# A change to a kernel

A Trainium2 kernel in Tile for eight cores. Each change is traced through the code before it is run; then its result is given, and at the end why.

## The inputs

From the reference program:

~~~python
kernel_name = 'mk_seq_postln_d1_jaxref_r8_f10af3'
~~~

The reference program's inputs, by name, type and shape, before any split over the cores:

~~~text
L0_attn_x: bfloat16 [4, 512, 128]
L0_attn_W_qkv: bfloat16 [384, 128]
L0_attn_W_out: bfloat16 [128, 128]
L0_ffn_gate_w: bfloat16 [64, 128]
L0_ffn_gate_bias: bfloat16 [64]
L0_ffn_Wg: bfloat16 [64, 88, 128]
L0_ffn_Wu: bfloat16 [64, 88, 128]
L0_ffn_Wd: bfloat16 [64, 128, 88]
L0_ffn_Sg: bfloat16 [176, 128]
L0_ffn_Su: bfloat16 [176, 128]
L0_ffn_Sd: bfloat16 [128, 176]
~~~

## The kernel

This version passes the check below.

~~~python
import numpy as np
import ml_dtypes
import concourse.bass as bass
from concourse import mybir
F32 = mybir.dt.float32
BF = mybir.dt.bfloat16
F16 = mybir.dt.float16
ACT = mybir.ActivationFunctionType
ALU = mybir.AluOpType
CORES = ("core_a", "core_b", "hbm")
SC = 0.0625
DEN_MIN = 1e-6 * (8.0 ** 0.5) * SC
def input_shard_spec():
    return {
        "L0_attn_x": (("core_a", "core_b"), None, None),
        "L0_ffn_Wg": (CORES, None, None),
        "L0_ffn_Wu": (CORES, None, None),
        "L0_ffn_Wd": (CORES, None, None),
        "L0_ffn_Sg": (CORES, None),
        "L0_ffn_Su": (CORES, None),
        "L0_ffn_Sd": (None, CORES),
    }
def _tables():
    p = np.arange(128)
    causal = (p[:, None] <= p[None, :]) * SC
    head = (p[:, None] // 8 == np.arange(16)[None, :]) * SC
    blk = np.repeat(head[:, :, None], 9, axis=2).reshape(128, 144)
    jm = (p[:, None] // 8 % 4 == np.arange(4)[None, :]).astype(np.float32)
    fl = np.tile(np.array([[0.0, 1.0]], np.float32), (128, 1))
    c32 = np.concatenate([jm, fl], axis=1).astype(np.float32)
    tab = np.concatenate([causal.astype(np.float16), blk.astype(np.float16),
                          np.ascontiguousarray(c32).view(np.float16)], axis=1)
    e2 = np.zeros((4, 32, 2, 128))
    for k in range(2):
        for r in range(120):
            e2[:, 8 * k + r % 8, k, r] = 1.0
        e2[:, 16, k, 120:] = 1.0
    return np.ascontiguousarray(tab), e2.reshape(128, 256).astype(ml_dtypes.bfloat16)
def kernel(tc, ins, outs):
    nc = tc.nc
    PE, DVE, ACTE, POOL, SP = nc.tensor, nc.vector, nc.scalar, nc.gpsimd, nc.sync
    ins = {k: v[tuple(slice(None) for _ in v.shape)] for k, v in ins.items()}
    out = outs[0][:, :, :]
    tab_np, e2_np = _tables()
    tab_d = nc.inline_tensor(tab_np, "ctab")
    e2_d = nc.inline_tensor(e2_np, "e2tab")
    x_d = ins["L0_attn_x"]
    from contextlib import ExitStack
    with ExitStack() as es:
        cst = es.enter_context(tc.sbuf_pool(name="cst", bufs=1))
        wk = es.enter_context(tc.sbuf_pool(name="wk", bufs=1))
        rot = es.enter_context(tc.sbuf_pool(name="rot", bufs=6))
        ps = es.enter_context(tc.psum_pool(name="ps", bufs=8))
        def bank(dt=F32):
            return ps.tile([128, 512 if dt == F32 else 1024], dt, name="bank", tag="bank")
        wA = wk.tile([128, 8, 768], BF, name="wA")
        wB = wk.tile([128, 8, 768], BF, name="wB")
        wD = wk.tile([128, 8, 768], BF, name="wD")
        every = [wk.tile([32, 8, 256], BF, name=f"every{h}") for h in range(4)]
        cc = es.enter_context(tc.collective(replica_groups=[list(range(8))],
                                            shared_outs=[wA[:], wD[:], wB[:], *(e[:] for e in every)], sems=7))
        es.enter_context(tc.manual_schedule())
        def send(k, dst, src):
            n = cc.remote_dma_broadcast_einops(dst[:], src, remote_sem=cc.sems[k], repeat="R p f -> S p R f")
            cc.wait_inc(cc.sems[k], n, acquire=[dst[:]])
        xs = wk.tile([128, 4, 128], BF, name="xs")
        wq = wk.tile([128, 3, 128], BF, name="wq")
        natG = wk.tile([128, 768], BF, name="natG")
        natU = wk.tile([128, 768], BF, name="natU")
        natD = wk.tile([128, 768], BF, name="natD")
        tab = cst.tile([128, 284], F16, name="tab")
        wo = wk.tile([128, 128], BF, name="wo")
        gw = wk.tile([64, 128], BF, name="gw")
        gbias = cst.tile([128, 64], BF, name="gbias")
        e2 = cst.tile([128, 2, 128], BF, name="e2")
        SP.dma_start(out=xs[:], in_=x_d[0].rearrange("(p c) e -> p c e", p=128))
        ACTE.dma_start(out=wq[:], in_=ins["L0_attn_W_qkv"].rearrange("(o s) e -> o s e", o=128))
        warm = cst.tile([128, 256], BF, name="warm")
        inv = cst.tile([128, 128], BF, name="inv")
        DVE.memset(inv[:], 1.0 / 128.0)
        DVE.memset(warm[:], 1.0)
        DVE.memset(natG[96:128, :], 0.0)
        DVE.memset(natU[96:128, :], 0.0)
        DVE.memset(natD[:], 0.0)
        gu = []
        for nat, w, s in ((natG, "L0_ffn_Wg", "L0_ffn_Sg"), (natU, "L0_ffn_Wu", "L0_ffn_Su")):
            W = ins[w].rearrange("e i h -> e (i h)")
            S = ins[s].rearrange("i h -> (i h)")
            gu.append([(nat[0:112, :], W[:, 0:14 * 768].rearrange("e (i f) -> i e f", i=14)),
                       (nat[112:120, 0:512], W[:, 14 * 768:88 * 128]),
                       (nat[120:123, :], S[0:3 * 768].rearrange("(r f) -> r f", r=3)),
                       (nat[123:124, 0:512], S[3 * 768:22 * 128].rearrange("(r f) -> r f", r=1))])
        def ld(eng, w, k):
            eng.dma_start(out=gu[w][k][0], in_=gu[w][k][1])
        ACTE.dma_start(out=tab[:], in_=tab_d[:, :])
        ACTE.preload_act_table(ACT.Exp)
        ld(SP, 0, 0)
        ld(SP, 1, 0)
        for k in (1, 2, 3):
            ld(SP, 0, k)
            ld(SP, 1, k)
        nD = natD[:].rearrange("h (e i) -> h e i", e=8)
        SP.dma_start(out=nD[:, :, 0:88], in_=ins["L0_ffn_Wd"].rearrange("e h i -> h e i"))
        SP.dma_start(out=nD[:, 0:3, 90:96], in_=ins["L0_ffn_Sd"][:, 0:18].rearrange("h (r t) -> h r t", t=6))
        SP.dma_start(out=nD[:, 3, 90:94], in_=ins["L0_ffn_Sd"][:, 18:22])
        SP.dma_start(out=wo[:], in_=ins["L0_attn_W_out"])
        SP.dma_start(out=gw[:], in_=ins["L0_ffn_gate_w"])
        SP.dma_start(out=gbias[:], in_=ins["L0_ffn_gate_bias"].partition_broadcast(128))
        SP.dma_start(out=e2[:], in_=e2_d[:, :].rearrange("p (k r) -> p k r", k=2))
        idb = cst.tile([128, 128], BF, name="idb")
        idh = cst.tile([128, 128], F16, name="idh")
        idf = cst.tile([128, 128], F32, name="idf")
        neg = cst.tile([128, 128], BF, name="neg")
        def ident(t):
            POOL.memset(t[:], 0.0)
            POOL.affine_select(out=t[:], in_=t[:], compare_op=ALU.not_equal, fill=1.0,
                               base=0, pattern=[[-1, 128]], channel_multiplier=1)
        ident(idb)
        POOL.memset(neg[:], 0.0)
        POOL.affine_select(out=neg[:], in_=neg[:], compare_op=ALU.is_ge, fill=-1.0e30,
                           base=0, pattern=[[1, 128]], channel_multiplier=-1)
        POOL.tensor_copy(idh[:], idb[:])
        ident(idf)
        mone = cst.tile([128, 1], F32, name="mone")
        V = wk.tile([128, 4, 16, 9], F16, name="V")
        DVE.memset(mone[:], -1.0)
        eps = cst.tile([128, 1], F32, name="eps")
        DVE.memset(eps[:], 1e-5)
        DVE.memset(V[:, :, :, 8:9], 1.0)
        half_dv = DVE.partition_id() % 2
        pF = bank()
        def fill(k, w=128):
            for _ in range(k):
                PE.matmul(pF[:, 0:w], lhsT=warm[:, 0:128], rhs=warm[:, 0:w], start=True, stop=True)
        fill(1, 256)
        pq = bank()
        pk = bank()
        for t in (pq, pk):
            PE.matmul(t[:, 0:256], lhsT=inv[:], rhs=warm[:, 0:256], start=True, stop=False)
        pkvs = {}
        for g in (1, 0):
            pkvs[g] = bank()
            PE.matmul(pkvs[g][:].rearrange("p (c s d) -> p c s d", c=2, s=2)[:, :, 0, :], lhsT=inv[:],
                      rhs=warm[:, 0:256].rearrange("p (c d) -> p c d", c=2), start=True, stop=False,
                      skip_group_check=True)
        fill(4)
        wqT = wk.tile([128, 384], BF, name="wqT")
        xo = wk.tile([128, 256], BF, name="xo")
        xp = wk.tile([128, 256], BF, name="xp")
        pb = bank(BF)
        for c in range(4):
            PE.transpose(pb[:, c * 128:(c + 1) * 128], xs[:, c, :], idb[:])
        pbt = pb[:, 0:512].rearrange("p (c t) -> p t c", c=4)
        DVE.tensor_copy(xo[:].rearrange("p (t c) -> p t c", c=4), pbt[:, bass.ds(half_dv * 64, 64), :])
        DVE.tensor_copy(xp[:].rearrange("p (t c) -> p t c", c=4), pbt[:, 0:64, :])
        pb = bank(BF)
        for c in range(3):
            PE.transpose(pb[:, c * 128:(c + 1) * 128], wq[:, c, :], idb[:])
        ACTE.copy(wqT[:].rearrange("p (o s) -> p o s", s=3), pb[:, 0:384].rearrange("p (s o) -> p o s", s=3))
        fill(5)
        PE.matmul(pq[:, 0:256], lhsT=wqT[:, 0:128], rhs=xo[:], start=False, stop=True)
        PE.matmul(pk[:, 0:256], lhsT=wqT[:, 128:256], rhs=xo[:], start=False, stop=True)
        for g in (1, 0):
            for c in range(2):
                lt = (xp, xo)[g][:, c * 128:(c + 1) * 128]
                PE.matmul(pkvs[g][:, c * 256:(c + 1) * 256], lhsT=lt, rhs=wqT[:, 128:384], start=False,
                          stop=(c == 1), skip_group_check=True)
        mines = [wk.tile([128, 768], BF, name=f"mine{k}") for k in range(3)]
        natP = wk.tile([128, 6, 128], BF, name="natP")
        def wtrans(h, ks=range(6), pb=None):
            pb = pb or bank(BF)
            for k in ks:
                if h == 1:
                    src = natP[:, k, :]
                else:
                    t = k % 3 + 3 * (h // 2)
                    src = (natG, natU)[k // 3][:, t * 128:(t + 1) * 128]
                PE.transpose(pb[:, k * 128:(k + 1) * 128], src, idb[:])
            return pb
        neg4 = neg[:].unsqueeze(1).to_broadcast([128, 4, 128])
        sbanks = {}
        def premask(c, r):
            pa = bank()
            PE.matmul(pa[:].rearrange("p (j l) -> p j l", j=4), lhsT=idb[:], rhs=neg4, start=True, stop=False)
            sbanks[c, r] = pa
        premask(0, 1)
        premask(0, 3)
        premask(0, 0)
        pA = wtrans(0)
        flag = cst.tile([128, 1], F32, name="flag")
        smask = cst.tile([128, 288], F16, name="smask")
        jm = tab[:, 272:280].bitcast(F32)
        fl = tab[:, 280:284].bitcast(F32)
        DVE.tensor_copy(flag[:], fl[:, bass.ds(half_dv, 1)])
        DVE.tensor_scalar(smask[:, 0:144], tab[:, 128:272], flag[:], None, op0=ALU.mult)
        DVE.tensor_copy(smask[:, 144:288], tab[:, 128:272])
        qT = wk.tile([128, 256], F16, name="qT")
        kT = wk.tile([128, 256], F16, name="kT")
        eq = wk.tile([128, 256], F32, name="eq")
        ek = wk.tile([128, 256], F32, name="ek")
        qx = wk.tile([128, 4, 256], F16, name="qx")
        Ks = {g: wk.tile([128, 2, 128], F16, name=f"K{g}") for g in range(2)}
        eks = {g: wk.tile([128, 2, 128], F32, name=f"ek{g}") for g in range(2)}
        pvs = {g: pkvs[g][:].rearrange("p (c s d) -> p c s d", c=2, s=2) for g in range(2)}
        ACTE.activation(eq[:], pq[:, 0:256], ACT.Exp, bias=mone[:])
        ACTE.activation(ek[:], pk[:, 0:256], ACT.Exp, bias=mone[:])
        for g in (1, 0):
            ACTE.activation(eks[g][:], pvs[g][:, :, 0, :], ACT.Exp, bias=mone[:])
            ACTE.copy(V[:, 2 * g:2 * g + 2, :, 0:8], pvs[g][:, :, 1, :].rearrange("p c (h d) -> p c h d", h=16))
        DVE.scalar_tensor_tensor(qT[:], eq[:], 1.0, pq[:, 0:256], op0=ALU.min, op1=ALU.max)
        for j in range(4):
            DVE.tensor_scalar(qx[:, j, :], qT[:], jm[:, j:j + 1], None, op0=ALU.mult)
        DVE.scalar_tensor_tensor(kT[:], ek[:], 1.0, pk[:, 0:256], op0=ALU.min, op1=ALU.max)
        for g in (1, 0):
            DVE.scalar_tensor_tensor(Ks[g][:], eks[g][:], 1.0, pvs[g][:, :, 0, :], op0=ALU.min, op1=ALU.max)
        ACTE.copy(mines[0][:], pA[:, 0:768])
        att = [wk.tile([128, 4, 4, 128], F16, name=f"att{c}") for c in range(2)]
        causal4 = tab[:, 0:128].unsqueeze(1).to_broadcast([128, 4, 128])
        def scores(c):
            pas = {}
            for r in range(4):
                on_act = (c, r) in sbanks
                pas[r] = sbanks[c, r] if on_act else bank()
                PE.matmul(pas[r][:].rearrange("p (j l) -> p j l", j=4),
                          lhsT=kT[32 * r:32 * r + 32, c * 128:(c + 1) * 128],
                          rhs=qx[32 * r:32 * r + 32, :, c * 128:(c + 1) * 128], start=not on_act, stop=True)
            return pas
        def mask(c, r, pas):
            pa3 = pas[r][:].rearrange("p (j l) -> p j l", j=4)
            if (c, r) in sbanks:
                ACTE.activation(att[c][:, r], pa3, ACT.Relu, scale=SC)
            else:
                DVE.tensor_tensor(att[c][:, r], pa3, causal4, op=ALU.mult)
        for a in (0, 3):
            POOL.tensor_copy(natP[:, a:a + 3, :].rearrange("h t (i e) -> h t i e", e=8),
                             natD[:].rearrange("h (e i t) -> h t i e", e=8, t=6)[:, a:a + 3])
        fill(3)
        pa0 = scores(0)
        for r in (1, 3, 0, 2):
            mask(0, r, pa0)
        send(0, wA, mines[0][:])
        pS = bank()
        Vf = V[:].rearrange("p c h d -> p c (h d)")
        PE.matmul(pS[:, 0:144], lhsT=Ks[0][:, 0, :], rhs=Vf[:, 0, :], start=True, stop=False, skip_group_check=True)
        PE.matmul(pS[:, 0:144], lhsT=Ks[0][:, 1, :], rhs=Vf[:, 1, :], start=False, stop=False, skip_group_check=True)
        PE.matmul(pS[:, 144:288], lhsT=Ks[1][:, 0, :], rhs=Vf[:, 2, :], start=False, stop=True, skip_group_check=True)
        S = wk.tile([128, 288], F16, name="S")
        DVE.tensor_tensor(S[:], pS[:, 0:288], smask[:], op=ALU.mult)
        fill(4)
        premask(1, 1)
        premask(1, 3)
        premask(1, 0)
        pa1 = scores(1)
        for r in (1, 3, 0, 2):
            mask(1, r, pa1)
        def numer(c):
            pn = bank()
            po = pn[:, 0:144]
            qc = qT[:, c * 128:(c + 1) * 128]
            PE.matmul(po, lhsT=qc, rhs=S[:, 0:144], start=True, stop=False, skip_group_check=True)
            if c == 1:
                PE.matmul(po, lhsT=qc, rhs=S[:, 144:288], start=False, stop=False, skip_group_check=True)
            heads(c, pn, (1, 3, 2))
            return pn, po.rearrange("p (h d) -> p h d", d=9)
        def heads(c, pn, rs):
            for r in rs:
                for h in range(4 * r, 4 * r + 4):
                    PE.matmul(pn[:, h * 9:(h + 1) * 9], lhsT=att[c][:, r, h % 4, :], rhs=V[:, 2 + c, h, :],
                              start=False, stop=(h == 3), skip_group_check=True)
        rden = wk.tile([128, 2, 16], F32, name="rden")
        ao = wk.tile([128, 2, 128], F16, name="ao")
        aoT = wk.tile([128, 2, 128], F16, name="aoT")
        woT = wk.tile([128, 128], F16, name="woT")
        gwT = wk.tile([128, 64], BF, name="gwT")
        x1 = wk.tile([128, 2, 128], F32, name="x1")
        xb = wk.tile([128, 256], F16, name="xb")
        rw = wk.tile([128, 2, 4, 32], BF, name="rw")
        POOL.memset(rw[:], 0.0)
        POOL.memset(rw[:, :, :, 16:17], 1.0)
        mhalf = cst.tile([128, 2], F32, name="mhalf")
        POOL.memset(mhalf[:], -0.5)
        def norm_steps(c, pn):
            return (lambda: DVE.tensor_scalar(rden[:, c], pn[:, :, 8], DEN_MIN, None, op0=ALU.max),
                    lambda: DVE.reciprocal(rden[:, c], rden[:, c]),
                    lambda: DVE.tensor_tensor(ao[:, c].rearrange("p (h d) -> p h d", d=8), pn[:, :, 0:8],
                                              rden[:, c].unsqueeze(2).to_broadcast([128, 16, 8]), op=ALU.mult))
        def ao_transposed(c):
            pt = pns[c][:, 160:224].bitcast(F16)
            PE.transpose(pt, ao[:, c, :], idh[:])
            DVE.tensor_copy(aoT[:, c], pt)
        def out_proj(c):
            py = pns[c][:, 256:384]
            PE.matmul(py, lhsT=xo[:, c * 128:(c + 1) * 128], rhs=idb[:], start=True, stop=False,
                      skip_group_check=True)
            PE.matmul(py, lhsT=aoT[:, c], rhs=woT[:], start=False, stop=True, skip_group_check=True)
            return py
        def ln_steps(y, nm, dst):
            st = wk.tile([128, 6], F32, name=nm + "st")
            mv = wk.tile([128, 2], F32, name=nm + "mv")
            rs = wk.tile([128, 1], F32, name=nm + "rs")
            return (lambda: DVE.bn_stats(st[:], y),
                    lambda: DVE.bn_aggr(mv[:], st[:]),
                    lambda: DVE.tensor_scalar(rs[:], mv[:, 1:2], 1e-5, None, op0=ALU.add),
                    lambda: POOL.tensor_tensor(rs[:], rs[:], mhalf[:, 0:1], op=ALU.pow),
                    lambda: DVE.tensor_scalar(dst, y, mv[:, 0:1], rs[:], op0=ALU.subtract, op1=ALU.mult))
        xl = wk.tile([128, 256], F16, name="xl")
        pfs = {}
        def x1_transposed(c):
            pfs[c] = pns[c][:, 384:512]
            PE.transpose(pfs[c], x1[:, c, :], idf[:])
        def x1_high(c):
            ACTE.copy(xb[:, c * 128:(c + 1) * 128], pfs[c])
        def x1_low(c):
            cv = slice(c * 128, (c + 1) * 128)
            DVE.tensor_tensor(xl[:, cv], pfs[c], xb[:, cv], op=ALU.subtract)
        pns = {}
        pns[0], pn = numer(0)
        heads(0, pns[0], (0,))
        for f in norm_steps(0, pn):
            f()
        gb2 = cst.tile([128, 64], F32, name="gb2")
        DVE.tensor_scalar(gb2[:], gbias[:], 0.5, None, op0=ALU.add)
        pB = wtrans(2)
        PE.transpose(pB[:, 768:896], wo[:], idb[:])
        PE.transpose(pB[:, 896:960], gw[:], idb[0:64, 0:64])
        ACTE.copy(woT[:], pB[:, 768:896])
        ACTE.copy(mines[2][:], pB[:, 0:768])
        send(2, wB, mines[2][:])
        ACTE.copy(gwT[:], pB[:, 896:960])
        pns[1], pn = numer(1)
        ao_transposed(0)
        heads(1, pns[1], (0,))
        pD = wtrans(1)
        ACTE.copy(mines[1][:], pD[:, 0:768])
        ACTE.preload_act_table(ACT.Silu)
        n1 = norm_steps(1, pn)
        py0 = out_proj(0)
        l0 = ln_steps(py0, "n1a", x1[:, 0, :])
        n1[0]()
        n1[1]()
        l0[0]()
        n1[2]()
        l0[1]()
        l0[2]()
        l0[3]()
        fill(3)
        ao_transposed(1)
        l0[4]()
        fill(3)
        py1 = out_proj(1)
        l1 = ln_steps(py1, "n1b", x1[:, 1, :])
        fill(5)
        x1_transposed(0)
        x1_high(0)
        send(1, wD, mines[1][:])
        tiles = [(c, t) for t in range(6) for c in range(8)]
        msq = [wk.tile([128, 4, 256], BF, name=f"ms{q}") for q in range(12)]
        ums = {}
        rwx = wk.tile([128, 8, 256], BF, name="rwx")
        pbs = {}
        CQ = 4
        def half(i):
            q, k = divmod(i, 2)
            if q < CQ:
                return msq[q][:, :, k * 128:(k + 1) * 128]
            return msq[q][:, 2 * k:2 * k + 2, :]
        def flat(i, t):
            return t.rearrange("p (k t) -> p k t", k=4 if i < 2 * CQ else 2)
        def up(i, w):
            pb = pbs["gu"[w], i] = bank()
            q, h = divmod(i, 2)
            if q < CQ:
                todo = [(k, xb[:, h * 128:(h + 1) * 128]) for k in range(4)]
            else:
                todo = [(2 * h + k, xb[:]) for k in range(2)]
            width = 512 // len(todo)
            for j, (k, xr) in enumerate(todo):
                c, t = tiles[4 * q + k]
                W = (wA, wB)[t // 3][:].rearrange("p c (w t r) -> p c w t r", w=2, t=3)
                PE.matmul(pb[:, j * width:(j + 1) * width], lhsT=W[:, c, w, t % 3, :], rhs=xr, start=True, stop=True)
        def silu(i):
            ACTE.activation(half(i), flat(i, pbs["g", i][:]), ACT.Silu)
        def uout(i):
            ums[i] = wk.tile([128, 512], BF, name=f"u{i}")
            ACTE.copy(ums[i][:], pbs["u", i][:])
        def mul(i):
            u = ums[i] if i in ums else pbs["u", i]
            (POOL if KIND[i] == "P" else DVE).tensor_tensor(half(i), half(i), flat(i, u[:]), op=ALU.mult)
        def weigh(q, part, eng):
            c0 = tiles[4 * q][0]
            if part is None:
                v, w = msq[q][:], rwx[:, c0:c0 + 4, :]
            elif q < CQ:
                v, w = half(2 * q + part), rwx[:, c0:c0 + 4, part * 128:(part + 1) * 128]
            else:
                v, w = half(2 * q + part), rwx[:, c0 + 2 * part:c0 + 2 * part + 2, :]
            eng.tensor_tensor(v, v, w, op=ALU.mult)
        def down(i, last):
            for b in range(2):
                for k in range(2):
                    c, t = tiles[2 * i + k]
                    hv = msq[i // 2][:, 2 * (i % 2) + k, :].rearrange("p (t b) -> p b t", b=2)
                    PE.matmul(pbs["O"][:, b * 128:(b + 1) * 128], lhsT=hv[:, b, :],
                              rhs=wD[:, c, t * 128:(t + 1) * 128], start=False,
                              stop=(last and k == 1), skip_group_check=True)
        sc = wk.tile([128, 2, 64], F32, name="sc")
        th = wk.tile([128, 2, 64], F32, name="th")
        sf = wk.tile([128, 2, 64], F32, name="sf")
        m8 = wk.tile([128, 16, 8], F32, name="m8")
        gs = wk.tile([128, 2, 8], F32, name="gs")
        g8 = wk.tile([128, 2, 8], F32, name="g8")
        gr = wk.tile([128, 2, 8], F32, name="gr")
        mk = wk.tile([128, 2, 64], F32, name="mk")
        t8 = wk.tile([128, 2, 8], F32, name="t8")
        tr = wk.tile([128, 2, 64], F32, name="tr")
        sel = wk.tile([128, 2, 64], F32, name="sel")
        ws = wk.tile([128, 2], F32, name="ws")
        rwT = wk.tile([128, 256], BF, name="rwT")
        sfg = sf[:].rearrange("p c (g e) -> p (c g) e", e=8)
        def r_router(c):
            cv = slice(c * 128, (c + 1) * 128)
            for x in (xb, xl):
                PE.matmul(pns[c][:, 0:64], lhsT=x[:, cv], rhs=gwT[:], start=(x is xb), stop=(x is xl),
                          skip_group_check=True)
        def r_tanh(c):
            ACTE.activation(th[:, c, :], pns[c][:, 0:64], ACT.Tanh, scale=0.5)
        def r_resid():
            pbs["O"] = bank()
            for b in range(2):
                PE.matmul(pbs["O"][:, b * 128:(b + 1) * 128], lhsT=xb[:].rearrange("p (t b) -> p b t", b=2)[:, b, :],
                          rhs=idh[:], start=(b == 0), stop=False, skip_group_check=True)
        def r0(c):
            DVE.scalar_tensor_tensor(sf[:, c, :], th[:, c, :], 0.5, gb2[:], op0=ALU.mult, op1=ALU.add)
        def r_sc():
            POOL.tensor_scalar(sc[:], th[:], 0.5, 0.5, op0=ALU.mult, op1=ALU.add)
        def r1(c):
            for g in range(8 * c, 8 * c + 8):
                DVE.max(out=m8[:, g, :], in_=sfg[:, g, :])
        def r2():
            DVE.tensor_tensor(gs[:].rearrange("p c g -> p (c g)"), m8[:, :, 0], m8[:, :, 1], op=ALU.add)
        def r3():
            for c in range(2):
                DVE.max(out=g8[:, c, :], in_=gs[:, c, :])
        def r4():
            DVE.memset(g8[:, :, 4:8], -3.0e38)
            for c in range(2):
                DVE.match_replace(out=gr[:, c, :], in_to_replace=g8[:, c, :], in_values=gs[:, c, :],
                                  imm_value=-1.0e38)
        def r5():
            DVE.scalar_tensor_tensor(mk[:].rearrange("p c (g e) -> p (c g) e", e=8),
                                     gr[:].rearrange("p c g -> p (c g)").unsqueeze(2).to_broadcast([128, 16, 8]),
                                     -1.0e38, sfg, op0=ALU.is_equal, op1=ALU.mult)
        def r6():
            for c in range(2):
                DVE.max(out=t8[:, c, :], in_=mk[:, c, :])
        def r7():
            for c in range(2):
                DVE.match_replace(out=tr[:, c, :], in_to_replace=t8[:, c, :], in_values=mk[:, c, :],
                                  imm_value=-1.0e38)
        def r8():
            for c in range(2):
                DVE.scalar_tensor_tensor(sel[:, c, :], tr[:, c, :], -1.0e38, sc[:, c, :], op0=ALU.is_equal,
                                         op1=ALU.mult, accum_out=ws[:, c:c + 1])
        def r9():
            DVE.tensor_scalar(ws[:], ws[:], 1e-20, None, op0=ALU.add)
        def r10():
            DVE.reciprocal(ws[:], ws[:])
        def r11():
            for c in range(2):
                DVE.tensor_scalar(rw[:, c, :, 0:16], sel[:, c, :].rearrange("p (r j) -> p r j", r=4), ws[:, c:c + 1], 2.5, op0=ALU.mult, op1=ALU.mult)
        def r12():
            pbs["rw"] = bank(BF)
            for c in range(2):
                PE.transpose(pbs["rw"][:, c * 128:(c + 1) * 128], rw[:, c].rearrange("p r j -> p (r j)"), idb[:])
        def r12b():
            DVE.tensor_copy(rwT[:], pbs["rw"][:, 0:256])
        def expand():
            for q in range(4):
                pbs[q] = bank()
            for k in range(2):
                for q in range(4):
                    PE.matmul(pbs[q][:, k * 256:(k + 1) * 256], lhsT=e2[32 * q:32 * q + 32, k, :],
                              rhs=rwT[32 * q:32 * q + 32, :], start=True, stop=True)
        def expand_out(q):
            (ACTE.copy if EXPAND_ON[q] == "A" else DVE.tensor_copy)(
                rwx[:, 2 * q:2 * q + 2, :].rearrange("p c t -> p (c t)"), pbs[q][:])
        KIND = "XPXPPXXXXXXXXDPPDDDDPXDP"
        WEIGH = "NNDMSDNNSDSS"
        EXPAND_ON = "DAAA"
        ORDER = """
bn1 ag1 ep1 g4 xl0 pw1 g6 s4 lg0 g2 ap1 u0 th0 s6 g0 sf0 pf1 ra s2 u6 u4 xb1 u2 m6 s0
u3 u1 v4 xl1 m0 lg1 v1 m4 m2 th1 g1 v3 g5 sf1 s1 g14 rb sc g7 s14 g8 m1 g10 r2 s7 u7 r3
g11 r4 s10 m7 s5 r5 s11 r6 u10 g13 s8 r7 g12 m10 s13 g9 u8 r8 s12 u15 r9 m8 s9 g3 u5 v15
u14 r10 m5 u9 s3 u12 r11 g15 v14 u20 m3 m9 tp s15 u17 rwT u11 v20 m12 g22 m14 v17 m11 e0
s22 u21 x0 x1 m15 u19 g19 x2 h4a u18 g21 h4b x3 h6a resid d8 h2 g18 s21 d9 h1b v18 g23 m21
d5 h1a v19 d12 d4 h0b s19 g17 h10b g20 h3b s18 h5 d3 d21 s20 d2 m18 s17 d11 m19 h7a g16
h7b s23 u16 m17 u22 s16 d15 h9 m20 u13 v16 d14 h3a u23 v13 h8b d18 h0a d19 m16 v23 d17
h10a v22 d6 h8a d7 m13 d20 m23 d16 m22 d0 h6b d1 h11a d10 d13 h11b d22 d23
        """.split()
        steps = dict(sc=r_sc, r2=r2, r3=r3, r4=r4, r5=r5, r6=r6, r7=r7,
                     r8=r8, r9=r9, r10=r10, r11=r11, tp=r12, rwT=r12b, resid=r_resid, e0=expand,
                     bn1=l1[0], ag1=l1[1], ep1=l1[2], pw1=l1[3], ap1=l1[4], pf1=lambda: x1_transposed(1),
                     xb1=lambda: x1_high(1), xl0=lambda: x1_low(0), xl1=lambda: x1_low(1))
        for c in range(2):
            for nm, f in (("lg", r_router), ("th", r_tanh), ("sf", r0), ("r", r1)):
                steps[f"{nm}{'ab'[c] if nm == 'r' else c}"] = lambda f=f, c=c: f(c)
        last_down = [s for s in ORDER if s[0] == "d"][-1]
        for s in ORDER:
            if s in steps:
                steps[s]()
                continue
            k, v = s[0], int(s[1:].rstrip("ab"))
            if k == "F":
                fill(v)
            elif k in "gu":
                up(v, "gu".index(k))
            elif k == "s":
                silu(v)
            elif k == "v":
                uout(v)
            elif k == "m":
                mul(v)
            elif k == "x":
                expand_out(v)
            elif k == "h":
                w = WEIGH[v]
                if s[-1] in "ab":
                    h = "ab".index(s[-1])
                    weigh(v, h, POOL if (w, h) in (("N", 0), ("M", 1)) else DVE)
                else:
                    weigh(v, None, POOL if w == "P" else DVE)
            else:
                down(v, s == last_down)
        fin = wk.tile([128, 2, 128], BF, name="fin")
        yo = [pbs["O"][:, 0:128], pbs["O"][:, 128:256]]
        st = wk.tile([128, 2, 6], F32, name="n2st")
        mv = wk.tile([128, 2, 2], F32, name="n2mv")
        sd = wk.tile([128, 2], F32, name="n2sd")
        ACTE.preload_act_table(ACT.Sqrt)
        for c in range(2):
            DVE.bn_stats(st[:, c, :], yo[c])
        for c in range(2):
            DVE.bn_aggr(mv[:, c, :], st[:, c, :])
        ACTE.activation(sd[:], mv[:, :, 1], ACT.Sqrt, bias=eps[:])
        DVE.reciprocal(sd[:], sd[:])
        for c in range(2):
            DVE.tensor_scalar(fin[:, c, :], yo[c], mv[:, c, 0:1], sd[:, c:c + 1], op0=ALU.subtract, op1=ALU.mult)
        fv = fin[:].rearrange("p c e -> p (c e)")
        of = out.rearrange("b t e -> (b t) e").rearrange("(r p b) e -> p r (b e)", r=8, b=2)
        for h in range(4):
            hp = slice(32 * h, 32 * h + 32)
            send(3 + h, every[h], fv[hp])
            (ACTE if h % 2 else SP).dma_start(out=of[hp], in_=every[h][:])
~~~

## The check

Each version is built for the chip and then run in the instruction-level simulator with its race detector on. The run must end, and the outputs must be finite and agree with the reference within bounds. A version can fail by a data race, a semaphore race, a deadlock, NaN or inf, wrong values, a read of memory that it has not written, or a refusal by the build. The simulator fills memory that was never written with NaN and refuses most reads of bytes that still belong to an earlier tile. Tile gives a tile its slot at its first write; tiles of one tag take their slots in the order in which the code first writes them, while other ready work may be reordered; a deadlock over slots is found when the kernel is built.

## Change 1, to the kernel above

~~~diff
--- before.py
+++ after.py
@@ -484,18 +484,18 @@
         def expand_out(q):
             (ACTE.copy if EXPAND_ON[q] == "A" else DVE.tensor_copy)(
                 rwx[:, 2 * q:2 * q + 2, :].rearrange("p c t -> p (c t)"), pbs[q][:])
-        KIND = "XPXPPXXXXXXXXDPPDDDDPXDP"
-        WEIGH = "NNDMSDNNSDSS"
-        EXPAND_ON = "DAAA"
+        KIND = "XXXPXPPXXXXXXPPPXXXXXXXX"
+        WEIGH = "NDDDDMNSMDMS"
+        EXPAND_ON = "AAAA"
         ORDER = """
-bn1 ag1 ep1 g4 xl0 pw1 g6 s4 lg0 g2 ap1 u0 th0 s6 g0 sf0 pf1 ra s2 u6 u4 xb1 u2 m6 s0
-u3 u1 v4 xl1 m0 lg1 v1 m4 m2 th1 g1 v3 g5 sf1 s1 g14 rb sc g7 s14 g8 m1 g10 r2 s7 u7 r3
-g11 r4 s10 m7 s5 r5 s11 r6 u10 g13 s8 r7 g12 m10 s13 g9 u8 r8 s12 u15 r9 m8 s9 g3 u5 v15
-u14 r10 m5 u9 s3 u12 r11 g15 v14 u20 m3 m9 tp s15 u17 rwT u11 v20 m12 g22 m14 v17 m11 e0
-s22 u21 x0 x1 m15 u19 g19 x2 h4a u18 g21 h4b x3 h6a resid d8 h2 g18 s21 d9 h1b v18 g23 m21
-d5 h1a v19 d12 d4 h0b s19 g17 h10b g20 h3b s18 h5 d3 d21 s20 d2 m18 s17 d11 m19 h7a g16
-h7b s23 u16 m17 u22 s16 d15 h9 m20 u13 v16 d14 h3a u23 v13 h8b d18 h0a d19 m16 v23 d17
-h10a v22 d6 h8a d7 m13 d20 m23 d16 m22 d0 h6b d1 h11a d10 d13 h11b d22 d23
+bn1 ag1 ep1 pw1 xl0 g4 g0 s4 lg0 ap1 u6 u2 th0 s0 pf1 sf0 u0 ra xb1 g2 v6 u4 u5 xl1 s2
+m4 u9 lg1 v5 g9 m2 u8 th1 g1 s9 sc g16 sf1 m0 s1 g12 g8 s16 u1 rb g3 s8 u13 m9 u3 s3 g7 r2
+m1 s12 u11 g22 s7 r3 g10 m8 u7 v3 g21 r4 s10 m7 u12 m3 u10 s21 r5 g6 m10 g11 s22 g13 r6 s6
+u16 m12 u19 s13 m6 u22 r7 s11 u18 m16 g20 v13 g15 r8 s20 u21 m22 m13 g14 s15 u15 r9 m21
+g23 s14 g19 r10 v15 m11 u20 u23 s19 r11 g5 m15 g18 m20 s23 tp s5 m19 u17 u14 s18 m5 g17
+rwT m23 v14 s17 m18 e0 m14 m17 x3 x1 h7b h5b x2 h11b resid d15 h6b x0 d23 h3 h10b d13 d11
+h8a d7 h4 d6 h6a d16 h2 d21 d8 d9 h1 d5 h8b d12 h5a d4 h7a d2 d10 h9 h0a d3 d17 h10a d18
+h11a d19 h0b d14 d22 d1 d0 d20
         """.split()
         steps = dict(sc=r_sc, r2=r2, r3=r3, r4=r4, r5=r5, r6=r6, r7=r7,
                      r8=r8, r9=r9, r10=r10, r11=r11, tp=r12, rwT=r12b, resid=r_resid, e0=expand,
~~~

### Trace

1. The diff, hunk by hunk.
   - `KIND`: which halves `mul` runs on POOL. Touches `ums[i]` and the `u` banks.
   - `WEIGH`: which engine does the routing multiply. Touches `msq[q]` and `rwx`.
   - `EXPAND_ON`: "DAAA" to "AAAA", so `expand_out(0)` moves from DVE to ACT.
   - `ORDER`: the whole interleaving. Touches the eight slots of tag "bank", `xb`, `xl`, the router chain, `rwx` and the accumulating bank `pbs["O"]`. No shapes or semaphore lines change.

2. `KIND`. The string has 24 characters, with P at 3, 5, 6, 13, 14 and 15. `mul` runs those on POOL with `u = ums[i] if i in ums else pbs["u", i]`. The Trainium skill's PSUM page says GpSimd cannot touch PSUM, so each P needs its `v` step before its `m`. The order has v6..m6, v5..m5, v3..m3, v13..m13, v15..m15 and v14..m14. All six are covered. The X halves have no `v` and run on DVE with one PSUM input and one SBUF input, which is legal. Thirteen `u{i}` tiles become six, so SBUF use falls.

3. Completeness of `ORDER`. Counting by number gives 24 `g`, 24 `u`, 24 `s`, 24 `m` and 24 `d`, each index once. The `h` steps cover whole q = 1, 2, 3, 4, 9, and both a and b of q = 0, 5, 6, 7, 8, 10, 11. No half is missing, and none is weighed twice.

4. Can a gate or up matmul read `xb` before it is written? `xb1` writes columns 128:256; columns 0:128 were written by `x1_high(0)` before the loop. Steps before `xb1` are g4, g0, u6, u2 and u0. All have i < 8 and even i, so `up` takes `xb[:, 0:128]`. The first odd half is u5 and the first half with i >= 8 is u9; both come after `xb1`.

5. Layer norm and router chain. `bn1 ag1 ep1 pw1 ... ap1 ... pf1 ... xb1 ... xl1 ... lg1 ... th1` keeps its order. `xl0` precedes `lg0`, which precedes `th0 sf0 ra`; `th1 ... sc ... sf1 ... rb` then leads to r2. After that r3 to r11, tp, rwT and e0 run ascending. `lg0` has start=True in the bank that also holds `pfs[0]`. The start clears bits, not data, and `xl0` has already read it. For pns[1], `xl1` comes before `lg1` and `ap1` before `pf1`.

6. Bank occupancy. Does any first write find eight tiles still needing a later reader? On entry only pns[0] and pns[1] are live; `pF` has its last use in `fill(5)`, and the earlier transpose banks have had their copies.
   - First trips: g4 3, g0 4, s4 3, u6 4, u2 5, th0 frees pns[0] giving 4, s0 3, u0 4, g2 5, v6 4, u4 5, u5 6, s2 5, m4 4, u9 5, v5 4, g9 5, m2 4, u8 5, and th1 frees pns[1] giving 4.
   - Middle: at u10 the live set is u13, u11, g22, g21, u12, u10, six. s21 and g6 keep six; m10 five; g11 six; s22 five; g13 six.
   - Later: at g18 the set is u19, u18, g23, u20, u23, g5, g18, seven. m20 and s23 bring five, tp six, s5 five, m19 four, u17 and u14 six, s18 five, g17 six.
   - End: rwT five, m23 four, v14 three, s17 two, m18 one (u17). e0 takes four more, five. m17 leaves four, x3, x1 and x2 one, and resid makes two.
   
   The peak is seven of eight.

7. Is u13 a danger, living from its write to `v13` across far more than eight first writes? Only a fixed rotation would collide. The old order holds `pbs["O"]` to the end while g18, g23, g17, g20, g16, u16, u22, u13 and u23 are first written after it, so slots come from whatever is free. With at most seven live, every slot wait points to a reader earlier in the code, so no cycle forms.

8. Does each `m` follow its `s`? Examples: s4 then m4, s16 then m16, s22 then m22, s21 then m21, s5 then m5, s17 then m17. The walk in step 6 removed each `g` at its `s` and each unevacuated `u` at its `m`; no removal met an absent tile. All 24 `m` steps come before x3.

9. `expand_out` against `weigh`. c0 is 0 for even q and 4 for odd q, and x{q} fills c = 2q and 2q+1.
   - After x3 and x1: h7b and h5b read c 6:8, from x3. After x2: h11b reads c 6:8, h6b reads c 2:4, from x1.
   - After x0: h3 needs x2 and x3; h10b needs x1; h8a, h4, h6a, h2 need x0 or x1 and x0. The rest follow.
   
   No `rwx` byte is read before it is written. An ACT copy from a PSUM bank to bf16 SBUF is already the form used for the other three.

10. Engines in `weigh`. POOL gets h0a and h6a (N, a) and h5b, h8b and h10b (M, b). Their operands are `msq` and `rwx`, both SBUF. DVE's partner halves are disjoint: token columns for q = 0, chunk pairs for q >= 4.

11. `down`. For q >= 4, `2 * (i % 2) + k` matches part a for even i and b for odd. d15 follows h7b, d23 h11b, d13 h6b, d11 h5b, d16 h8a, d21 h10b, d12 h6a, d10 h5a, d17 h8b, d14 h7a, d22 h11a and d20 h10a. For q < 4 whole tokens are read: d7 and d6 follow h3, d5 and d4 follow h2, d2 and d3 follow h1, and d1 and d0 follow h0b, the later of the two. d8 and d9 follow h4; d18 and d19 follow h9.

12. Accumulation in `pbs["O"]`. `resid` precedes d15. Its b = 0 matmul has start=True, and b = 1 falls on cleared bits and overwrites. Every `down` has start=False, which adds. No other tile can share the bank while it lives. `last_down` is computed as d20.

13. Cross-core weights. wB is first read for i >= 12, now by g16; wA by g4; wD by d15. The sends and their `wait_inc(..., acquire=[dst[:]])` all stand before the loop, unchanged, and no send depends on a step in `ORDER`. PE blocking on wA before pf1 therefore waits on nothing later.

14. Weighing. No fault was found. The riskiest access is the seventh live bank at g18, closed by m20, s23 and s5 before the next allocations can pile up. Next is POOL reading `u` for the new P halves, closed by the six `v` steps. Rounding changes only through fewer bf16 evacuations. The forecast is a pass.

Verdict before the run: it passes the check (chance of passing: 95 in 100).

### Result

The version passed the check.

## Why change 1 passed

A near version read memory that it had not written, or went out of bounds:

~~~text
concourse.bass_interp.WorkerFailure: Worker process crashed during simulation: 1 (exit code 1), 3 (exit code 1), 4 (exit code 1), 5 (exit code 1), 6 (exit code 1), 7 (exit code 1), 8 (exit code 1)
Worker 1 raised RuntimeError: Attempt to read data for sbuf tensor xb_314 (id: 59) accessed memory that's partially uninitialized
(The other workers' errors are in this exception's `raised`, and on stderr.)
~~~

From that version to this one:

~~~diff
--- before.py
+++ after.py
@@ -485,16 +485,16 @@
             (ACTE.copy if EXPAND_ON[q] == "A" else DVE.tensor_copy)(
                 rwx[:, 2 * q:2 * q + 2, :].rearrange("p c t -> p (c t)"), pbs[q][:])
-        KIND = "XXPPXPXPPXPXDXXDPDDPXDPX"
-        WEIGH = "DMSDDPSMDDSN"
-        EXPAND_ON = "ADDA"
+        KIND = "XXXPXPPXXXXXXPPPXXXXXXXX"
+        WEIGH = "NDDDDMNSMDMS"
+        EXPAND_ON = "AAAA"
         ORDER = """
-bn1 ag1 ep1 xl0 pw1 g0 g2 s0 lg0 g4 ap1 u0 th0 s2 u8 sf0 m0 pf1 s4 g6 u2 ra xb1 u4 s6
-u6 u3 xl1 v2 m4 u7 lg1 v8 m2 m6 th1 v7 u1 sf1 g5 v3 rb g7 sc g3 s5 g1 r2 g11 s7 r3 u10 r4
-s1 r5 m7 s11 r6 m1 v10 r7 s3 u5 r8 g10 v5 g9 m3 r9 u11 r10 s10 r11 g8 g13 m11 s9 tp m5 u9
-s13 rwT g20 m9 u13 s8 g16 m10 m13 s20 e0 s16 x1 u18 g17 x0 m8 g23 x2 x3 u20 h6b g18 v18 h5
-u23 h3 s18 resid d13 g19 h2b s17 g21 h0 d7 s23 d6 m20 g22 s21 d1 h1b u19 s19 m23 d10 u15
-v19 h10a d11 h4 v15 u22 m19 u16 s22 u14 m18 d9 h11b v22 g15 h2a u17 v16 h9 g14 m22 d5 v17
-d4 h1a s14 d19 m17 d8 m16 s15 d2 m14 d20 d3 m15 u21 h11a g12 h7a v21 u12 h8 d23 s12 d14
-m21 h7b d0 v12 d16 h10b d22 m12 d17 d21 h6a d18 d15 d12
+bn1 ag1 ep1 pw1 xl0 g4 g0 s4 lg0 ap1 u6 u2 th0 s0 pf1 sf0 u0 ra xb1 g2 v6 u4 u5 xl1 s2
+m4 u9 lg1 v5 g9 m2 u8 th1 g1 s9 sc g16 sf1 m0 s1 g12 g8 s16 u1 rb g3 s8 u13 m9 u3 s3 g7 r2
+m1 s12 u11 g22 s7 r3 g10 m8 u7 v3 g21 r4 s10 m7 u12 m3 u10 s21 r5 g6 m10 g11 s22 g13 r6 s6
+u16 m12 u19 s13 m6 u22 r7 s11 u18 m16 g20 v13 g15 r8 s20 u21 m22 m13 g14 s15 u15 r9 m21
+g23 s14 g19 r10 v15 m11 u20 u23 s19 r11 g5 m15 g18 m20 s23 tp s5 m19 u17 u14 s18 m5 g17
+rwT m23 v14 s17 m18 e0 m14 m17 x3 x1 h7b h5b x2 h11b resid d15 h6b x0 d23 h3 h10b d13 d11
+h8a d7 h4 d6 h6a d16 h2 d21 d8 d9 h1 d5 h8b d12 h5a d4 h7a d2 d10 h9 h0a d3 d17 h10a d18
+h11a d19 h0b d14 d22 d1 d0 d20
         """.split()
         steps = dict(sc=r_sc, r2=r2, r3=r3, r4=r4, r5=r5, r6=r6, r7=r7,
~~~

The easiest break is a gate or up matmul that reads `xb` before both halves exist. `x1_high(0)` writes columns 0:128 ahead of the loop; `xb1` writes 128:256 inside it. In `up`, `if q < CQ:` selects `xb[:, h * 128:(h + 1) * 128]`, and the other branch reads `xb[:]`. With `CQ = 4`, every half from 8 up and every odd half below 8 needs `xb1` first. Those code lines are the deciding rule.

This version puts only g4, g0, u6, u2 and u0 ahead of `xb1`: even and below 8, so all read columns 0:128. The first odd half is u5 and the first half from 8 up is u9, both after it.

The near version has `s2 u8 sf0 m0 pf1 s4 g6 u2 ra xb1`. Half 8 gives q = 4, so its matmuls stream the whole of `xb` with 128 of 256 columns unwritten. The message says `xb_314` is "partially uninitialized", which fits. It names no instruction, but u8 follows by elimination: every other `xb` reader written before `xb1` there (`xl0`, `lg0`, g0, g2, g4, g6, u0, u2) uses columns 0:128.

The trace in hindsight. The forecast was right. Step 4 decided it: it listed the gate and up readers of `xb` ahead of `xb1` and separated halves below 8 from the rest, exactly where the near version broke. Step 6 recounts correctly: six live banks at u10, seven at g18, five after e0, two after resid.

Step 14 is false in "Rounding changes only through fewer bf16 evacuations": the order of the `down` additions into `pbs["O"]` also changed, with d15 first and d20 last where d8 was first and d23 last. Step 13's statements that the sends "all stand before the loop" and that "no send depends on a step in `ORDER`" hold only for the three weight sends: the four sends of `every[h]` stand after the loop and read `fin`, which is computed from `pbs["O"]`. The pass settles the doubts over slots and accuracy in the simulator; a chip was not run.

To carry over. When a step list is reordered around a buffer written in halves, work out from the index which columns each reader takes, and check that every whole-width reader stands after the second write.
